# A change to a kernel

A Trainium2 kernel in Tile for eight cores. Each change is traced through the code before it is run; then its result is given, and at the end why.

## The inputs

From the reference program:

~~~python
kernel_name = 'mk_adaln_d1_jaxref_r8_9ac680'
_drawn_inputs = setup_float32
def setup_float32(seed: int=0):
    np.random.seed(seed)
    _w = jnp.asarray
    def _L0_attn_setup():
        import jax, jax.numpy as jnp
        import numpy as np
        B, S, D = (1, 512, 128)
        H, W = (16, 64)
        HD = D // H
        key = jax.random.key(0)
        k1, k2, k3 = jax.random.split(key, 3)
        x = jax.random.normal(k1, (B, S, D), dtype=jnp.float32)
        w_qkv = jax.random.normal(k2, (D, 3 * D), dtype=jnp.float32) * 0.02
        w_out = jax.random.normal(k3, (D, D), dtype=jnp.float32) * 0.02
        return {'x': x, 'w_qkv': w_qkv, 'w_out': w_out}
    _L0_attn_in = _L0_attn_setup()
    def _L0_ffn_setup():
        import jax, jax.numpy as jnp
        import numpy as np
        DIM = 128
        HID = 352
        E = 8
        TOPK = 2
        B, S = (4, 128)
        key = jax.random.key(0)
        k_x, k_g, k1, k2, k3 = jax.random.split(key, 5)
        scale_d = 1.0 / np.sqrt(DIM)
        scale_h = 1.0 / np.sqrt(HID)
        return {'x': jax.random.normal(k_x, (B, S, DIM), dtype=jnp.float32), 'Wg': jax.random.normal(k_g, (E, DIM), dtype=jnp.float32) * scale_d, 'W1': jax.random.normal(k1, (E, HID, DIM), dtype=jnp.float32) * scale_d, 'W3': jax.random.normal(k3, (E, HID, DIM), dtype=jnp.float32) * scale_d, 'W2': jax.random.normal(k2, (E, DIM, HID), dtype=jnp.float32) * scale_h}
    _L0_ffn_in = _L0_ffn_setup()
    _L0_c = _w((lambda *s: np.random.randn(*s).astype(np.float32) * 0.05)(8, 128))
    _L0_wmod = _w((lambda *s: np.random.randn(*s).astype(np.float32) * 0.05)(128, 6 * 128) * 128 ** (-0.5))
    _d = {'L0_attn_x': _L0_attn_in['x'], 'L0_attn_w_qkv': _L0_attn_in['w_qkv'], 'L0_attn_w_out': _L0_attn_in['w_out'], 'L0_ffn_Wg': _L0_ffn_in['Wg'], 'L0_ffn_W1': _L0_ffn_in['W1'], 'L0_ffn_W3': _L0_ffn_in['W3'], 'L0_ffn_W2': _L0_ffn_in['W2'], 'L0_c': _L0_c, 'L0_wmod': _L0_wmod}
    _x0 = _d['L0_attn_x']
    _d['L0_attn_x'] = jax.random.normal(jax.random.fold_in(jax.random.key(0), 1), (8, 256, 128), dtype=_x0.dtype)
    del _x0
    return _d
def setup_float32(seed=0):
    import zlib
    import numpy as np
    out = dict(_drawn_inputs(seed))
    spreads = {}
    factors = {'L0_attn_w_qkv': 8.0, 'L0_attn_w_out': 8.0}
    for name, (base, spread) in spreads.items():
        noise = np.random.default_rng([zlib.crc32(name.encode()), seed]).standard_normal(out[name].shape)
        drawn = base * np.exp(spread * noise) if base else spread * noise
        out[name] = jnp.asarray(drawn.astype(out[name].dtype))
    for name, factor in factors.items():
        out[name] = (out[name] * factor).astype(out[name].dtype)
    return out
def setup_inputs():
    return {k: jnp.asarray(v).astype(jnp.bfloat16) for k, v in setup_float32(0).items()}
~~~

## The kernel

This version passes the check below.

~~~python
import concourse.bass as bass
import concourse.tile as tile
from concourse import mybir
BF = mybir.dt.bfloat16
F32 = mybir.dt.float32
ALU = mybir.AluOpType
AF = mybir.ActivationFunctionType
ET = mybir.EngineType
SH = ("core_a", "core_b", "hbm")
NEG = -1e30
def input_shard_spec():
    return {
        "L0_attn_x": (SH, None, None),
        "L0_c": (SH, None),
        "L0_ffn_W1": (SH, None, None),
        "L0_ffn_W3": (SH, None, None),
        "L0_ffn_W2": (SH, None, None),
    }
def kernel(tc, ins, outs):
    with tc.sbuf_pool(name="sb", bufs=1) as sb, \
         tc.tile_pool(name="ps", bufs=1, space=bass.MemoryType.PSUM) as pp:
        with tc.manual_schedule(engines={ET.PE, ET.Activation, ET.DVE, ET.Pool}):
            emit(tc, sb, pp, ins, outs[0])
def emit(tc, sb, pp, ins, out_d):
    nc = tc.nc
    V, S, G, T = nc.vector, nc.scalar, nc.gpsimd, nc.tensor
    x_d, c_d, wmod_d = ins["L0_attn_x"], ins["L0_c"], ins["L0_wmod"]
    wqkv_d, wout_d, wg_d = ins["L0_attn_w_qkv"], ins["L0_attn_w_out"], ins["L0_ffn_Wg"]
    w1_d, w3_d, w2_d = ins["L0_ffn_W1"], ins["L0_ffn_W3"], ins["L0_ffn_W2"]
    GRP = [list(range(8))]
    def bank(tag, name, dt=F32):
        return pp.tile([128, 512 if dt == F32 else 1024], dt, name=name, tag=tag, bufs=1)
    def st(shape, dt, name):
        return sb.tile(shape, dt, name=name)
    def flat(a):
        return a.rearrange("p a b -> p (a b)")
    S.preload_act_table_set("natural_log_exp_and_others")
    x = st([128, 2, 128], BF, "x")
    nc.sync.dma_start(out=x[:], in_=x_d[0].rearrange("(t p) d -> p t d", p=128))
    ccol = st([128, 1], BF, "ccol")
    nc.sync.dma_start(out=ccol[:], in_=c_d[:, :].rearrange("o p -> p o"))
    wmod = st([128, 768], BF, "wmod")
    nc.sync.dma_start(out=wmod[:], in_=wmod_d[:, :])
    wqkv = st([128, 384], BF, "wqkv")
    nc.scalar.dma_start(out=wqkv[:], in_=wqkv_d[:, :])
    zb = st([128, 256], BF, "zb")
    V.memset(zb[:], 0.0)
    ident = st([128, 128], BF, "ident")
    V.memset(ident[:], 0.0)
    G.affine_select(out=ident[:], in_=ident[:], compare_op=ALU.not_equal, fill=1.0, base=0,
                    pattern=[[-1, 128]], channel_multiplier=1)
    mk = st([128, 2, 64], BF, "mk")
    V.memset(mk[:], 0.0)
    G.affine_select(out=mk[64:128], in_=mk[64:128], compare_op=ALU.is_ge, fill=NEG, base=0,
                    pattern=[[0, 2], [1, 64]], channel_multiplier=-1)
    mk0 = st([128, 2, 64], BF, "mk0")
    G.tensor_copy(out=mk0[:], in_=mk[:])
    G.memset(mk0[0:64, 0, :], NEG)
    w1r = st([128, 3, 128], BF, "w1r")
    w3r = st([128, 3, 128], BF, "w3r")
    w2r = st([128, 384], BF, "w2r")
    for wr_, wd in ((w1r, w1_d), (w3r, w3_d)):
        V.memset(wr_[96:128], 0.0)
        nc.sync.dma_start(out=wr_[0:117], in_=wd[0, 0:351].rearrange("(p c) d -> p c d", c=3))
    V.memset(w2r[:, 352:384], 0.0)
    nc.sync.dma_start(out=w2r[:, 0:352], in_=w2_d[0])
    for wr_, wd in ((w1r, w1_d), (w3r, w3_d)):
        nc.sync.dma_start(out=wr_[117:118, 0, :], in_=wd[0, 351:352])
    wout = st([128, 128], BF, "wout")
    nc.sync.dma_start(out=wout[:], in_=wout_d[:, :])
    wgr = st([8, 128], BF, "wgr")
    nc.sync.dma_start(out=wgr[:], in_=wg_d[:, :])
    eps = st([128, 1], F32, "eps")
    V.memset(eps[:], 1e-5)
    wqv = st([128, 4, 4, 32], BF, "wqv")
    V.memset(wqv[:], 0.0)
    hT = st([128, 320], BF, "hT")
    V.memset(hT[:, 0:64], 0.0)
    kT = st([128, 320], BF, "kT")
    V.memset(kT[:, 0:64], 0.0)
    om = st([128, 4, 32], BF, "om")
    V.memset(om[:], 0.0)
    for j in range(4):
        V.memset(om[:, j, 8 * j:8 * j + 8], 1.0)
    mhalf = st([128, 1], F32, "mhalf")
    V.memset(mhalf[:], -0.5)
    vm = st([128, 4, 4, 4, 32], BF, "vm")
    junk = bank("H", "junk")
    def warm(n, t=None):
        t = t or junk
        for _ in range(n):
            T.matmul(t[:, 0:256], lhsT=zb[:, 0:128], rhs=zb[:], start=True, stop=True)
    pt = st([128, 2, 4, 2, 4, 64], BF, "pt")
    SP = [[None] * 4, [None] * 4]
    def mask(p, g, tag):
        m = mk0 if p == 0 else mk
        SP[p][g] = bank(tag, "sp%d" % g)
        T.matmul(SP[p][g][:].rearrange("p (c j w) -> p c j w", c=2, j=4), lhsT=ident[:],
                 rhs=m[:].unsqueeze(2).to_broadcast([128, 2, 4, 64]), start=True, stop=False,
                 skip_group_check=True)
    warm(8)
    for g in range(4):
        mask(0, g, "ABCD"[g])
    st1 = st([128, 2, 6], F32, "st1")
    mv1 = st([128, 2, 2], F32, "mv1")
    xn1 = st([128, 2, 128], BF, "xn1")
    ec = st([128, 1], F32, "ec")
    e1 = st([128, 1], F32, "e1")
    er = st([128, 1], F32, "er")
    sc1 = st([128, 1], BF, "sc1")
    sc = st([128, 128], BF, "sc")
    l1 = st([128, 2], F32, "l1")
    r1 = st([128, 2], F32, "r1")
    S.activation(ec[:], ccol[:], AF.Exp, scale=-1.0)
    V.tensor_scalar(out=e1[:], in0=ec[:], scalar1=1.0, scalar2=None, op0=ALU.add)
    for t in range(2):
        V.bn_stats(out=st1[:, t, :], in_=x[:, t, :])
        V.bn_aggr(out=mv1[:, t, :], in_=st1[:, t, :])
        S.activation(l1[:, t:t + 1], mv1[:, t, 1:2], AF.Ln, bias=eps[:])
        S.activation(r1[:, t:t + 1], l1[:, t:t + 1], AF.Exp, scale=-0.5)
    V.reciprocal(out=er[:], in_=e1[:])
    V.tensor_tensor(out=sc1[:], in0=ccol[:], in1=er[:], op=ALU.mult)
    mps = bank("G", "mps")
    mcol = st([128, 4], F32, "mcol")
    for k, j in enumerate((0, 3, 1, 4)):
        T.matmul(mps[:, k:k + 1], lhsT=wmod[:, 128 * j:128 * j + 128], rhs=sc1[:], start=True, stop=True)
    xt = bank("E", "xt", BF)
    for t in range(2):
        V.tensor_scalar(out=xn1[:, t, :], in0=x[:, t, :], scalar1=mv1[:, t, 0:1], scalar2=r1[:, t:t + 1],
                        op0=ALU.subtract, op1=ALU.mult)
        T.transpose(xt[:, 128 * t:128 * t + 128], xn1[:, t, :], ident[:])
    S.copy(mcol[:, 0:2], mps[:, 0:2])
    S.activation(mcol[:, 2:4], mps[:, 2:4], AF.Identity, bias=1.0)
    V.tensor_scalar(out=hT[:, 64:192], in0=xt[:, 0:128], scalar1=mcol[:, 2:3], scalar2=mcol[:, 0:1],
                    op0=ALU.mult, op1=ALU.add)
    S.activation(hT[:, 192:320], xt[:, 128:256], AF.Identity, scale=mcol[:, 2:3], bias=mcol[:, 0:1])
    for j in range(4):
        G.tensor_copy(out=wqv[:, j, :, 8 * j:8 * j + 8],
                      in_=wqkv[:, 0:128].rearrange("p (g k) -> p g k", k=32)[:, :, 8 * j:8 * j + 8])
    G.tensor_tensor(out=sc[:], in0=ccol[:, 0:1].to_broadcast([128, 128]), in1=er[:, 0:1].to_broadcast([128, 128]),
                    op=ALU.mult)
    G.memset(vm[:, 0:2], 0.0)
    G.memset(vm[:, 2:4], 0.0)
    qv = st([128, 4, 256], BF, "qv")
    wloc = st([128, 3, 384], BF, "wloc")
    wall = st([128, 3, 8, 384], BF, "wall")
    w2v = w2r[:].rearrange("p (k c) -> p c k", c=3)
    wt01 = bank("F", "wt01", BF)
    def wt(i, o):
        T.transpose(o[:, 0:128], w1r[:, i, :], ident[:])
        T.transpose(o[:, 128:256], w3r[:, i, :], ident[:])
        T.transpose(o[:, 256:384], w2v[:, i, :], ident[:])
    kps = bank("H", "kps")
    def kq(t, qps):
        cs = slice(64 + 128 * t, 192 + 128 * t)
        T.matmul(kps[:, 128 * t:128 * t + 128], lhsT=wqkv[:, 128:256], rhs=hT[:, cs], start=True, stop=True)
        for j in range(4):
            T.matmul(qps[:, 128 * j:128 * j + 128], lhsT=wqv[:, j].rearrange("p g k -> p (g k)"), rhs=hT[:, cs],
                     start=True, stop=True)
    wt(1, wt01[:, 0:384])
    wt(2, wt01[:, 384:768])
    qps0 = bank("G", "qps0")
    kq(0, qps0)
    wt(0, xt[:, 256:640])
    V.tensor_copy(out=wloc[:, 1, :], in_=wt01[:, 0:384])
    S.copy(kT[:, 64:192], kps[:, 0:128])
    V.tensor_copy(out=qv[:, 0:2, 0:128], in_=qps0[:, 0:256].rearrange("p (j w) -> p j w", j=2))
    S.copy(qv[:, 2:4, 0:128], qps0[:, 256:512].rearrange("p (j w) -> p j w", j=2))
    V.tensor_copy(out=wloc[:, 2, :], in_=wt01[:, 384:768])
    qps1 = bank("F", "qps1")
    kq(1, qps1)
    S.copy(kT[:, 192:320], kps[:, 128:256])
    V.tensor_copy(out=wloc[:, 0, :], in_=xt[:, 256:640])
    CH = (1, 2, 0)
    with tc.collective(replica_groups=GRP, shared_outs=[wall[:]], sems=3) as cc:
        for k, i in enumerate(CH):
            cc.remote_dma_broadcast_einops(wall[:, i], wloc[:, i], remote_sem=cc.sems[k], repeat="R p f -> S p R f")
        for k, i in enumerate(CH):
            cc.wait_inc(cc.sems[k], 16, acquire=[wall[:, i]])
    qv4 = qv[:].rearrange("p j (c w) -> p j c w", w=64)
    atT = st([128, 2, 128], BF, "atT")
    rec = st([128, 2, 128], F32, "rec")
    def scores(p, gs):
        for ci in range(2):
            c = 2 * p + ci
            for g in gs:
                r = slice(32 * g, 32 * g + 32)
                T.matmul(SP[p][g][:, 256 * ci:256 * ci + 256].rearrange("p (j w) -> p j w", j=4),
                         lhsT=kT[r, 64 * c:64 * c + 128], rhs=qv4[r, :, c, :], start=False, stop=True,
                         skip_group_check=True)
    def exps(p, g):
        S.activation(pt[:, p, g].rearrange("p c j w -> p (c j w)"), SP[p][g][:], AF.Exp, scale=8.0 ** -0.5)
    def attend(p, av, gs):
        for j in range(4):
            for g in gs:
                T.matmul(av[32 * g:32 * g + 32, 128:256].rearrange("p (c w) -> p c w", c=2), lhsT=om[:, j, :],
                         rhs=pt[:, p, g, :, j, :], start=(j == 0), stop=(j == 3), skip_group_check=True,
                         tile_position=(0, 32 * g))
        for ci in range(2):
            for j in range(4):
                for g in gs:
                    T.matmul(av[32 * g:32 * g + 32, 64 * ci:64 * ci + 64], lhsT=vm[:, 2 * p + ci, j, g, :],
                             rhs=pt[:, p, g, ci, j, :], start=(j == 0), stop=(j == 3), skip_group_check=True,
                             tile_position=(0, 32 * g))
    scores(0, range(4))
    for g in range(4):
        exps(0, g)
    vps = bank("E", "vps")
    for c in range(4):
        T.matmul(vps[:, 128 * c:128 * c + 128], lhsT=hT[:, 64 * c:64 * c + 128], rhs=wqkv[:, 256:384],
                 start=True, stop=True)
    vsrc = vps[:].rearrange("p (c g k) -> p c g k", g=4, k=32)
    for j in range(4):
        V.tensor_copy(out=vm[:, :, j, :, 8 * j:8 * j + 8], in_=vsrc[:, :, :, 8 * j:8 * j + 8])
    V.tensor_copy(out=qv[:, :, 128:256], in_=qps1[:].rearrange("p (j w) -> p j w", j=4))
    mask(1, 0, "G")
    mask(1, 1, "H")
    gps = bank("F", "gps")
    T.matmul(gps[:, 0:128], lhsT=sc[:], rhs=wmod[:, 256:384], start=True, stop=True)
    T.matmul(gps[:, 128:256], lhsT=sc[:], rhs=wmod[:, 640:768], start=True, stop=True)
    sg = st([128, 256], F32, "sg")
    ab = st([128, 256], F32, "ab")
    gab = st([128, 256], F32, "gab")
    gb = st([128, 128], BF, "gb")
    woutg = st([128, 128], BF, "woutg")
    wgT = st([128, 8], BF, "wgT")
    V.tensor_scalar(out=sg[:], in0=gps[:, 0:256], scalar1=0.0, scalar2=0.5, op0=ALU.is_ge, op1=ALU.subtract)
    V.tensor_tensor(out=ab[:], in0=gps[:, 0:256], in1=sg[:], op=ALU.mult)
    V.scalar_tensor_tensor(out=gab[:], in0=ab[:], scalar=0.125, in1=sg[:], op0=ALU.max, op1=ALU.mult)
    V.scalar_tensor_tensor(out=woutg[:], in0=wout[:], scalar=4.0, in1=gab[:, 0:128], op0=ALU.mult, op1=ALU.mult)
    G.tensor_scalar(out=gb[:], in0=gab[:, 128:256], scalar1=4.0, scalar2=None, op0=ALU.mult)
    scores(1, (0, 1))
    mask(1, 2, "A")
    mask(1, 3, "B")
    scores(1, (2, 3))
    wgt_ps = bank("F", "wgt_ps", BF)
    T.transpose(wgt_ps[:, 0:8], wgr[:], ident[0:8, 0:8])
    av0 = bank("E", "av0")
    attend(0, av0, range(4))
    for g in range(4):
        exps(1, g)
    xn2 = st([128, 2, 128], BF, "xn2")
    h2T = st([128, 2, 128], BF, "h2T")
    xw = st([128, 2, 8, 128], BF, "xw")
    sm = [st([128, 64], F32, "sm%d" % t) for t in range(2)]
    wr = st([128, 2, 8], BF, "wr")
    lnd = st([128, 128], F32, "lnd")
    Y = [None, None]
    def out_proj(t, av, tag):
        if t == 0:
            V.reciprocal(out=rec[:, t, :], in_=av[:, 128:256])
        else:
            S.activation(lnd[:], av[:, 128:256], AF.Ln)
            S.activation(rec[:, t, :], lnd[:], AF.Exp, scale=-1.0)
        V.tensor_tensor(out=atT[:, t, :], in0=av[:, 0:128], in1=rec[:, t, :], op=ALU.mult)
        Y[t] = bank(tag, "y%d" % t)
        T.matmul(Y[t][:, 0:128], lhsT=ident[:], rhs=x[:, t, :], start=True, stop=False, skip_group_check=True)
        T.matmul(Y[t][:, 0:128], lhsT=atT[:, t, :], rhs=woutg[:], start=False, stop=True, skip_group_check=True)
    def ln2_stats(t):
        s = sm[t]
        V.bn_stats(out=s[:, 0:6], in_=Y[t][:, 0:128])
        V.bn_aggr(out=s[:, 8:10], in_=s[:, 0:6])
        if t == 0:
            S.activation(s[:, 10:11], s[:, 9:10], AF.Ln, bias=eps[:])
            S.activation(s[:, 11:12], s[:, 10:11], AF.Exp, scale=-0.5)
        else:
            G.tensor_tensor(out=s[:, 10:11], in0=s[:, 9:10], in1=eps[:], op=ALU.add)
            G.tensor_tensor(out=s[:, 11:12], in0=s[:, 10:11], in1=mhalf[:], op=ALU.pow)
    def ln2_apply(t, tag):
        s = sm[t]
        V.tensor_scalar(out=xn2[:, t, :], in0=Y[t][:, 0:128], scalar1=s[:, 8:9], scalar2=s[:, 11:12],
                        op0=ALU.subtract, op1=ALU.mult)
        xp = bank(tag, "xp", BF)
        T.transpose(xp[:, 0:128], xn2[:, t, :], ident[:])
        V.tensor_scalar(out=h2T[:, t, :], in0=xp[:, 0:128], scalar1=mcol[:, 3:4], scalar2=mcol[:, 1:2],
                        op0=ALU.mult, op1=ALU.add)
    def route(t, tag):
        s = sm[t]
        rp = bank(tag, "rp")
        T.matmul(rp[:, 0:8], lhsT=h2T[:, t, :], rhs=wgT[:], start=True, stop=True)
        V.max(out=s[:, 16:24], in_=rp[:, 0:8])
        S.activation(s[:, 24:25], s[:, 17:18], AF.Tanh, scale=-1.0, bias=s[:, 16:17])
        V.tensor_scalar(out=s[:, 40:48], in0=rp[:, 0:8], scalar1=s[:, 17:18], scalar2=0.5, op0=ALU.is_ge, op1=ALU.mult)
        V.scalar_tensor_tensor(out=s[:, 32:40], in0=rp[:, 0:8], scalar=s[:, 16:17], in1=s[:, 40:48], op0=ALU.is_ge,
                               op1=ALU.subtract)
        V.scalar_tensor_tensor(out=wr[:, t, :], in0=s[:, 32:40], scalar=s[:, 24:25], in1=s[:, 40:48], op0=ALU.mult,
                               op1=ALU.add)
    def weigh(t, i, tag):
        wp = bank(tag, "wp")
        for k in range(4):
            T.matmul(wp[:, 128 * k:128 * k + 128], lhsT=wr[:, t, 4 * i + k:4 * i + k + 1].to_broadcast([128, 128]),
                     rhs=ident[:], start=True, stop=True)
        V.tensor_tensor(out=xw[:, t, 4 * i:4 * i + 4, :], in0=wp[:].rearrange("p (e t) -> p e t", e=4),
                        in1=h2T[:, t, :].unsqueeze(1).to_broadcast([128, 4, 128]), op=ALU.mult)
    s1 = st([128, 2, 3, 8, 128], BF, "s1")
    gt = st([128, 2, 3, 8, 128], BF, "gt")
    w2g = st([128, 3, 8, 128], BF, "w2g")
    def scale_w2(i):
        G.tensor_tensor(out=w2g[:, i], in0=wall[:, i, :, 256:384], in1=gb[:].unsqueeze(1).to_broadcast([128, 8, 128]),
                        op=ALU.mult)
    def h1_stage(t, i, hf, tag):
        h1 = bank(tag, "h1")
        for k in range(4):
            T.matmul(h1[:, 128 * k:128 * k + 128], lhsT=wall[:, i, 4 * hf + k, 0:128], rhs=h2T[:, t, :],
                     start=True, stop=True)
        S.activation(flat(s1[:, t, i, 4 * hf:4 * hf + 4, :]), h1[:], AF.Silu)
    def h3_stage(t, i, hf, tag):
        h3 = bank(tag, "h3")
        for k in range(4):
            T.matmul(h3[:, 128 * k:128 * k + 128], lhsT=wall[:, i, 4 * hf + k, 128:256], rhs=xw[:, t, 4 * hf + k, :],
                     start=True, stop=True)
        V.tensor_tensor(out=flat(gt[:, t, i, 4 * hf:4 * hf + 4, :]), in0=h3[:],
                        in1=flat(s1[:, t, i, 4 * hf:4 * hf + 4, :]), op=ALU.mult)
    def y_stage(t, i, hf):
        for k in range(4):
            e = 4 * hf + k
            T.matmul(Y[t][:, 0:128], lhsT=gt[:, t, i, e, :], rhs=w2g[:, i, e, :], start=False, stop=True,
                     skip_group_check=True)
    ob = st([128, 2, 128], BF, "ob")
    allo = [st([128, 8, 128], BF, "allo%d" % t) for t in range(2)]
    units = [(i, hf) for i in CH for hf in range(2)]
    def finish(t):
        V.tensor_copy(out=ob[:, t, :], in_=Y[t][:, 0:128])
        with tc.collective(replica_groups=GRP, shared_outs=[allo[t][:]], sems=1) as cc:
            cc.remote_dma_broadcast_einops(flat(allo[t][:]), ob[:, t, :], remote_sem=cc.sems[0],
                                           repeat="R (a b) f -> S (R a) (b f)", sizes={"a": 16, "b": 8})
            cc.wait_inc(cc.sems[0], 16, acquire=[allo[t][:]])
        nc.sync.dma_start(out=out_d[:, 128 * t:128 * t + 128, :].rearrange("r (a b) d -> r a (b d)", a=16),
                          in_=flat(allo[t][:]))
    scale_w2(CH[0])
    out_proj(0, av0, "C")
    V.tensor_scalar(out=wgT[:], in0=wgt_ps[:, 0:8], scalar1=0.5, scalar2=None, op0=ALU.mult)
    ln2_stats(0)
    scale_w2(CH[1])
    av1 = bank("E", "av1")
    attend(1, av1, range(4))
    out_proj(1, av1, "D")
    S.preload_act_table_set("silu_and_others")
    ln2_apply(0, "F")
    h1 = iter("GHABGHABGHABGHAB")
    h3 = iter("EFEFEFEFEFEFEFEF")
    U = [(t, i, hf) for t in range(2) for i, hf in units]
    route(0, "G")
    h1_stage(*U[0], "H")
    h1_stage(*U[1], "A")
    ln2_stats(1)
    scale_w2(CH[2])
    weigh(0, 0, "E")
    h1_stage(*U[2], "B")
    weigh(0, 1, "F")
    ln2_apply(1, "G")
    n1 = 3
    HB = "GHAB"
    for k in range(12):
        if k == 1:
            route(1, "G")
        if k == 2:
            weigh(1, 0, "G")
        if k == 3:
            weigh(1, 1, "G")
        h3_stage(*U[k], "EF"[k % 2])
        if k + 3 < 12:
            h1_stage(*U[k + 3], "HAB"[(k + 3) % 3])
        if k >= 1:
            y_stage(*U[k - 1])
        if k == 7:
            finish(0)
    y_stage(*U[11])
    finish(1)
~~~

## The check

Each version is built for the chip and then run in the instruction-level simulator with its race detector on. The run must end, and the outputs must be finite and agree with the reference within bounds. A version can fail by a data race, a semaphore race, a deadlock, NaN or inf, wrong values, a read of memory that it has not written, or a refusal by the build. The simulator fills memory that was never written with NaN and refuses most reads of bytes that still belong to an earlier tile. Tile gives a tile its slot at its first write; tiles of one tag take their slots in the order in which the code first writes them, while other ready work may be reordered; a deadlock over slots is found when the kernel is built.

## Change 1, to the kernel above

~~~diff
--- before.py
+++ after.py
@@ -99,8 +99,9 @@
                  rhs=m[:].unsqueeze(2).to_broadcast([128, 2, 4, 64]), start=True, stop=False,
                  skip_group_check=True)
     warm(8)
-    for g in range(4):
-        mask(0, g, "ABCD"[g])
+    for g in range(3):
+        mask(0, g, "ABC"[g])
+    warm(4)
     st1 = st([128, 2, 6], F32, "st1")
     mv1 = st([128, 2, 2], F32, "mv1")
     xn1 = st([128, 2, 128], BF, "xn1")
@@ -112,25 +113,29 @@
     l1 = st([128, 2], F32, "l1")
     r1 = st([128, 2], F32, "r1")
     S.activation(ec[:], ccol[:], AF.Exp, scale=-1.0)
-    V.tensor_scalar(out=e1[:], in0=ec[:], scalar1=1.0, scalar2=None, op0=ALU.add)
+    V.bn_stats(out=st1[:, 0, :], in_=x[:, 0, :])
+    V.bn_stats(out=st1[:, 1, :], in_=x[:, 1, :])
     for t in range(2):
-        V.bn_stats(out=st1[:, t, :], in_=x[:, t, :])
         V.bn_aggr(out=mv1[:, t, :], in_=st1[:, t, :])
         S.activation(l1[:, t:t + 1], mv1[:, t, 1:2], AF.Ln, bias=eps[:])
         S.activation(r1[:, t:t + 1], l1[:, t:t + 1], AF.Exp, scale=-0.5)
-    V.reciprocal(out=er[:], in_=e1[:])
-    V.tensor_tensor(out=sc1[:], in0=ccol[:], in1=er[:], op=ALU.mult)
+    V.tensor_scalar(out=e1[:], in0=ec[:], scalar1=1.0, scalar2=None, op0=ALU.add)
     mps = bank("G", "mps")
     mcol = st([128, 4], F32, "mcol")
+    xt = bank("E", "xt", BF)
+    for t in range(2):
+        if t == 0:
+            V.reciprocal(out=er[:], in_=e1[:])
+            V.tensor_tensor(out=sc1[:], in0=ccol[:], in1=er[:], op=ALU.mult)
+        V.tensor_scalar(out=xn1[:, t, :], in0=x[:, t, :], scalar1=mv1[:, t, 0:1], scalar2=r1[:, t:t + 1],
+                        op0=ALU.subtract, op1=ALU.mult)
     for k, j in enumerate((0, 3, 1, 4)):
         T.matmul(mps[:, k:k + 1], lhsT=wmod[:, 128 * j:128 * j + 128], rhs=sc1[:], start=True, stop=True)
-    xt = bank("E", "xt", BF)
-    for t in range(2):
-        V.tensor_scalar(out=xn1[:, t, :], in0=x[:, t, :], scalar1=mv1[:, t, 0:1], scalar2=r1[:, t:t + 1],
-                        op0=ALU.subtract, op1=ALU.mult)
-        T.transpose(xt[:, 128 * t:128 * t + 128], xn1[:, t, :], ident[:])
+    T.transpose(xt[:, 0:128], xn1[:, 0, :], ident[:])
     S.copy(mcol[:, 0:2], mps[:, 0:2])
     S.activation(mcol[:, 2:4], mps[:, 2:4], AF.Identity, bias=1.0)
+    warm(1)
+    T.transpose(xt[:, 128:256], xn1[:, 1, :], ident[:])
     V.tensor_scalar(out=hT[:, 64:192], in0=xt[:, 0:128], scalar1=mcol[:, 2:3], scalar2=mcol[:, 0:1],
                     op0=ALU.mult, op1=ALU.add)
     S.activation(hT[:, 192:320], xt[:, 128:256], AF.Identity, scale=mcol[:, 2:3], bias=mcol[:, 0:1])
@@ -145,32 +150,38 @@
     wloc = st([128, 3, 384], BF, "wloc")
     wall = st([128, 3, 8, 384], BF, "wall")
     w2v = w2r[:].rearrange("p (k c) -> p c k", c=3)
-    wt01 = bank("F", "wt01", BF)
     def wt(i, o):
         T.transpose(o[:, 0:128], w1r[:, i, :], ident[:])
         T.transpose(o[:, 128:256], w3r[:, i, :], ident[:])
         T.transpose(o[:, 256:384], w2v[:, i, :], ident[:])
+    def kproj(t):
+        T.matmul(kps[:, 128 * t:128 * t + 128], lhsT=wqkv[:, 128:256], rhs=hT[:, 64 + 128 * t:192 + 128 * t],
+                 start=True, stop=True)
+    def qproj(t, qps):
+        for j in range(4):
+            T.matmul(qps[:, 128 * j:128 * j + 128], lhsT=wqv[:, j].rearrange("p g k -> p (g k)"),
+                     rhs=hT[:, 64 + 128 * t:192 + 128 * t], start=True, stop=True)
+    wtA = bank("D", "wtA", BF)
+    wt(1, wtA[:, 0:384])
+    V.tensor_copy(out=wloc[:, 1, :], in_=wtA[:, 0:384])
+    qps0 = bank("G", "qps0")
     kps = bank("H", "kps")
-    def kq(t, qps):
-        cs = slice(64 + 128 * t, 192 + 128 * t)
-        T.matmul(kps[:, 128 * t:128 * t + 128], lhsT=wqkv[:, 128:256], rhs=hT[:, cs], start=True, stop=True)
-        for j in range(4):
-            T.matmul(qps[:, 128 * j:128 * j + 128], lhsT=wqv[:, j].rearrange("p g k -> p (g k)"), rhs=hT[:, cs],
-                     start=True, stop=True)
-    wt(1, wt01[:, 0:384])
-    wt(2, wt01[:, 384:768])
-    qps0 = bank("G", "qps0")
-    kq(0, qps0)
-    wt(0, xt[:, 256:640])
-    V.tensor_copy(out=wloc[:, 1, :], in_=wt01[:, 0:384])
+    kproj(0)
+    qproj(0, qps0)
+    kproj(1)
+    qps1 = bank("E", "qps1")
+    qproj(1, qps1)
     S.copy(kT[:, 64:192], kps[:, 0:128])
     V.tensor_copy(out=qv[:, 0:2, 0:128], in_=qps0[:, 0:256].rearrange("p (j w) -> p j w", j=2))
     S.copy(qv[:, 2:4, 0:128], qps0[:, 256:512].rearrange("p (j w) -> p j w", j=2))
-    V.tensor_copy(out=wloc[:, 2, :], in_=wt01[:, 384:768])
-    qps1 = bank("F", "qps1")
-    kq(1, qps1)
     S.copy(kT[:, 192:320], kps[:, 128:256])
-    V.tensor_copy(out=wloc[:, 0, :], in_=xt[:, 256:640])
+    wtB = bank("F", "wtB", BF)
+    wt(2, wtB[:, 0:384])
+    wt(0, wtB[:, 384:768])
+    mask(0, 3, "D")
+    V.tensor_copy(out=qv[:, :, 128:256], in_=qps1[:].rearrange("p (j w) -> p j w", j=4))
+    V.tensor_copy(out=wloc[:, 2, :], in_=wtB[:, 0:384])
+    V.tensor_copy(out=wloc[:, 0, :], in_=wtB[:, 384:768])
     CH = (1, 2, 0)
     with tc.collective(replica_groups=GRP, shared_outs=[wall[:]], sems=3) as cc:
         for k, i in enumerate(CH):
@@ -203,42 +214,44 @@
                              rhs=pt[:, p, g, ci, j, :], start=(j == 0), stop=(j == 3), skip_group_check=True,
                              tile_position=(0, 32 * g))
     scores(0, range(4))
-    for g in range(4):
-        exps(0, g)
-    vps = bank("E", "vps")
+    vps = bank("F", "vps")
     for c in range(4):
         T.matmul(vps[:, 128 * c:128 * c + 128], lhsT=hT[:, 64 * c:64 * c + 128], rhs=wqkv[:, 256:384],
                  start=True, stop=True)
+    for g in range(4):
+        exps(0, g)
     vsrc = vps[:].rearrange("p (c g k) -> p c g k", g=4, k=32)
     for j in range(4):
         V.tensor_copy(out=vm[:, :, j, :, 8 * j:8 * j + 8], in_=vsrc[:, :, :, 8 * j:8 * j + 8])
-    V.tensor_copy(out=qv[:, :, 128:256], in_=qps1[:].rearrange("p (j w) -> p j w", j=4))
     mask(1, 0, "G")
-    mask(1, 1, "H")
-    gps = bank("F", "gps")
-    T.matmul(gps[:, 0:128], lhsT=sc[:], rhs=wmod[:, 256:384], start=True, stop=True)
-    T.matmul(gps[:, 128:256], lhsT=sc[:], rhs=wmod[:, 640:768], start=True, stop=True)
+    T.matmul(kps[:, 256:384], lhsT=sc[:], rhs=wmod[:, 256:384], start=True, stop=True)
+    T.matmul(kps[:, 384:512], lhsT=sc[:], rhs=wmod[:, 640:768], start=True, stop=True)
+    gps = kps[:, 256:512]
     sg = st([128, 256], F32, "sg")
     ab = st([128, 256], F32, "ab")
     gab = st([128, 256], F32, "gab")
     gb = st([128, 128], BF, "gb")
     woutg = st([128, 128], BF, "woutg")
     wgT = st([128, 8], BF, "wgT")
-    V.tensor_scalar(out=sg[:], in0=gps[:, 0:256], scalar1=0.0, scalar2=0.5, op0=ALU.is_ge, op1=ALU.subtract)
-    V.tensor_tensor(out=ab[:], in0=gps[:, 0:256], in1=sg[:], op=ALU.mult)
+    V.tensor_scalar(out=sg[:], in0=gps, scalar1=0.0, scalar2=0.5, op0=ALU.is_ge, op1=ALU.subtract)
+    V.tensor_tensor(out=ab[:], in0=gps, in1=sg[:], op=ALU.mult)
     V.scalar_tensor_tensor(out=gab[:], in0=ab[:], scalar=0.125, in1=sg[:], op0=ALU.max, op1=ALU.mult)
     V.scalar_tensor_tensor(out=woutg[:], in0=wout[:], scalar=4.0, in1=gab[:, 0:128], op0=ALU.mult, op1=ALU.mult)
     G.tensor_scalar(out=gb[:], in0=gab[:, 128:256], scalar1=4.0, scalar2=None, op0=ALU.mult)
+    mask(1, 1, "A")
     scores(1, (0, 1))
-    mask(1, 2, "A")
-    mask(1, 3, "B")
+    mask(1, 2, "B")
+    mask(1, 3, "C")
     scores(1, (2, 3))
     wgt_ps = bank("F", "wgt_ps", BF)
     T.transpose(wgt_ps[:, 0:8], wgr[:], ident[0:8, 0:8])
     av0 = bank("E", "av0")
     attend(0, av0, range(4))
+    junk2 = bank("D", "junk2")
+    warm(6, junk2)
     for g in range(4):
         exps(1, g)
+    V.tensor_scalar(out=wgT[:], in0=wgt_ps[:, 0:8], scalar1=0.5, scalar2=None, op0=ALU.mult)
     xn2 = st([128, 2, 128], BF, "xn2")
     h2T = st([128, 2, 128], BF, "h2T")
     xw = st([128, 2, 8, 128], BF, "xw")
@@ -256,9 +269,10 @@
         Y[t] = bank(tag, "y%d" % t)
         T.matmul(Y[t][:, 0:128], lhsT=ident[:], rhs=x[:, t, :], start=True, stop=False, skip_group_check=True)
         T.matmul(Y[t][:, 0:128], lhsT=atT[:, t, :], rhs=woutg[:], start=False, stop=True, skip_group_check=True)
-    def ln2_stats(t):
+    def ln2_bn(t):
+        V.bn_stats(out=sm[t][:, 0:6], in_=Y[t][:, 0:128])
+    def ln2_ag(t):
         s = sm[t]
-        V.bn_stats(out=s[:, 0:6], in_=Y[t][:, 0:128])
         V.bn_aggr(out=s[:, 8:10], in_=s[:, 0:6])
         if t == 0:
             S.activation(s[:, 10:11], s[:, 9:10], AF.Ln, bias=eps[:])
@@ -266,23 +280,31 @@
         else:
             G.tensor_tensor(out=s[:, 10:11], in0=s[:, 9:10], in1=eps[:], op=ALU.add)
             G.tensor_tensor(out=s[:, 11:12], in0=s[:, 10:11], in1=mhalf[:], op=ALU.pow)
-    def ln2_apply(t, tag):
+    def ln2_xn(t):
         s = sm[t]
         V.tensor_scalar(out=xn2[:, t, :], in0=Y[t][:, 0:128], scalar1=s[:, 8:9], scalar2=s[:, 11:12],
                         op0=ALU.subtract, op1=ALU.mult)
+    def ln2_tr(t, tag):
         xp = bank(tag, "xp", BF)
         T.transpose(xp[:, 0:128], xn2[:, t, :], ident[:])
-        V.tensor_scalar(out=h2T[:, t, :], in0=xp[:, 0:128], scalar1=mcol[:, 3:4], scalar2=mcol[:, 1:2],
-                        op0=ALU.mult, op1=ALU.add)
+        if t == 0:
+            V.tensor_scalar(out=h2T[:, t, :], in0=xp[:, 0:128], scalar1=mcol[:, 3:4], scalar2=mcol[:, 1:2],
+                            op0=ALU.mult, op1=ALU.add)
+        else:
+            S.activation(h2T[:, t, :], xp[:, 0:128], AF.Identity, scale=mcol[:, 3:4], bias=mcol[:, 1:2])
     def route(t, tag):
         s = sm[t]
         rp = bank(tag, "rp")
         T.matmul(rp[:, 0:8], lhsT=h2T[:, t, :], rhs=wgT[:], start=True, stop=True)
         V.max(out=s[:, 16:24], in_=rp[:, 0:8])
         S.activation(s[:, 24:25], s[:, 17:18], AF.Tanh, scale=-1.0, bias=s[:, 16:17])
+        if t == 0:
+            ln2_bn(1)
         V.tensor_scalar(out=s[:, 40:48], in0=rp[:, 0:8], scalar1=s[:, 17:18], scalar2=0.5, op0=ALU.is_ge, op1=ALU.mult)
         V.scalar_tensor_tensor(out=s[:, 32:40], in0=rp[:, 0:8], scalar=s[:, 16:17], in1=s[:, 40:48], op0=ALU.is_ge,
                                op1=ALU.subtract)
+        if t == 0:
+            ln2_ag(1)
         V.scalar_tensor_tensor(out=wr[:, t, :], in0=s[:, 32:40], scalar=s[:, 24:25], in1=s[:, 40:48], op0=ALU.mult,
                                op1=ALU.add)
     def weigh(t, i, tag):
@@ -295,22 +317,28 @@
     s1 = st([128, 2, 3, 8, 128], BF, "s1")
     gt = st([128, 2, 3, 8, 128], BF, "gt")
     w2g = st([128, 3, 8, 128], BF, "w2g")
-    def scale_w2(i):
-        G.tensor_tensor(out=w2g[:, i], in0=wall[:, i, :, 256:384], in1=gb[:].unsqueeze(1).to_broadcast([128, 8, 128]),
-                        op=ALU.mult)
+    h3s = st([128, 2, 2, 512], BF, "h3s")
+    def scale_w2(i, hf):
+        G.tensor_tensor(out=w2g[:, i, 4 * hf:4 * hf + 4], in0=wall[:, i, 4 * hf:4 * hf + 4, 256:384],
+                        in1=gb[:].unsqueeze(1).to_broadcast([128, 4, 128]), op=ALU.mult)
     def h1_stage(t, i, hf, tag):
         h1 = bank(tag, "h1")
         for k in range(4):
             T.matmul(h1[:, 128 * k:128 * k + 128], lhsT=wall[:, i, 4 * hf + k, 0:128], rhs=h2T[:, t, :],
                      start=True, stop=True)
         S.activation(flat(s1[:, t, i, 4 * hf:4 * hf + 4, :]), h1[:], AF.Silu)
-    def h3_stage(t, i, hf, tag):
+    def h3_stage(t, i, hf, tag, pool):
         h3 = bank(tag, "h3")
         for k in range(4):
             T.matmul(h3[:, 128 * k:128 * k + 128], lhsT=wall[:, i, 4 * hf + k, 128:256], rhs=xw[:, t, 4 * hf + k, :],
                      start=True, stop=True)
-        V.tensor_tensor(out=flat(gt[:, t, i, 4 * hf:4 * hf + 4, :]), in0=h3[:],
-                        in1=flat(s1[:, t, i, 4 * hf:4 * hf + 4, :]), op=ALU.mult)
+        if pool:
+            S.copy(h3s[:, t, i % 2], h3[:])
+            G.tensor_tensor(out=flat(gt[:, t, i, 4 * hf:4 * hf + 4, :]), in0=h3s[:, t, i % 2],
+                            in1=flat(s1[:, t, i, 4 * hf:4 * hf + 4, :]), op=ALU.mult)
+        else:
+            V.tensor_tensor(out=flat(gt[:, t, i, 4 * hf:4 * hf + 4, :]), in0=h3[:],
+                            in1=flat(s1[:, t, i, 4 * hf:4 * hf + 4, :]), op=ALU.mult)
     def y_stage(t, i, hf):
         for k in range(4):
             e = 4 * hf + k
@@ -318,52 +346,79 @@
                      skip_group_check=True)
     ob = st([128, 2, 128], BF, "ob")
     allo = [st([128, 8, 128], BF, "allo%d" % t) for t in range(2)]
-    units = [(i, hf) for i in CH for hf in range(2)]
+    units = [(i, hf) for hf in range(2) for i in CH]
     def finish(t):
-        V.tensor_copy(out=ob[:, t, :], in_=Y[t][:, 0:128])
+        S.copy(ob[:, t, :], Y[t][:, 0:128])
         with tc.collective(replica_groups=GRP, shared_outs=[allo[t][:]], sems=1) as cc:
             cc.remote_dma_broadcast_einops(flat(allo[t][:]), ob[:, t, :], remote_sem=cc.sems[0],
                                            repeat="R (a b) f -> S (R a) (b f)", sizes={"a": 16, "b": 8})
             cc.wait_inc(cc.sems[0], 16, acquire=[allo[t][:]])
         nc.sync.dma_start(out=out_d[:, 128 * t:128 * t + 128, :].rearrange("r (a b) d -> r a (b d)", a=16),
                           in_=flat(allo[t][:]))
-    scale_w2(CH[0])
-    out_proj(0, av0, "C")
-    V.tensor_scalar(out=wgT[:], in0=wgt_ps[:, 0:8], scalar1=0.5, scalar2=None, op0=ALU.mult)
-    ln2_stats(0)
-    scale_w2(CH[1])
+    for i in CH:
+        scale_w2(i, 0)
+    out_proj(0, av0, "H")
+    ln2_bn(0)
+    ln2_ag(0)
     av1 = bank("E", "av1")
     attend(1, av1, range(4))
+    ln2_xn(0)
+    ln2_tr(0, "F")
     out_proj(1, av1, "D")
     S.preload_act_table_set("silu_and_others")
-    ln2_apply(0, "F")
-    h1 = iter("GHABGHABGHABGHAB")
-    h3 = iter("EFEFEFEFEFEFEFEF")
     U = [(t, i, hf) for t in range(2) for i, hf in units]
+    off = (3, 5, 7, 9)
+    def H1(k):
+        h1_stage(*U[k], "ABC"[k % 3])
+    def H3(k):
+        h3_stage(*U[k], "EF"[k % 2], k in off)
+    def Yk(k):
+        y_stage(*U[k])
     route(0, "G")
-    h1_stage(*U[0], "H")
-    h1_stage(*U[1], "A")
-    ln2_stats(1)
-    scale_w2(CH[2])
+    H1(0)
+    H1(1)
     weigh(0, 0, "E")
-    h1_stage(*U[2], "B")
-    weigh(0, 1, "F")
-    ln2_apply(1, "G")
-    n1 = 3
-    HB = "GHAB"
-    for k in range(12):
-        if k == 1:
-            route(1, "G")
-        if k == 2:
-            weigh(1, 0, "G")
-        if k == 3:
-            weigh(1, 1, "G")
-        h3_stage(*U[k], "EF"[k % 2])
-        if k + 3 < 12:
-            h1_stage(*U[k + 3], "HAB"[(k + 3) % 3])
-        if k >= 1:
-            y_stage(*U[k - 1])
-        if k == 7:
-            finish(0)
-    y_stage(*U[11])
+    H1(2)
+    ln2_xn(1)
+    H3(0)
+    ln2_tr(1, "G")
+    H3(1)
+    weigh(0, 1, "G")
+    for i in CH:
+        scale_w2(i, 1)
+    H1(3)
+    H3(2)
+    Yk(0)
+    route(1, "G")
+    H1(4)
+    H3(3)
+    Yk(1)
+    H1(5)
+    H3(4)
+    Yk(2)
+    weigh(1, 0, "G")
+    H1(6)
+    H3(5)
+    Yk(4)
+    H1(7)
+    H3(6)
+    Yk(3)
+    weigh(1, 1, "G")
+    H1(8)
+    H3(7)
+    Yk(5)
+    finish(0)
+    H1(9)
+    H3(8)
+    Yk(6)
+    H1(10)
+    H3(9)
+    Yk(8)
+    H1(11)
+    H3(10)
+    Yk(7)
+    H3(11)
+    Yk(10)
+    Yk(9)
+    Yk(11)
     finish(1)
~~~

### Trace

1. Inventory by hunk.
   - Masks 0 to 2 of pass 0 stay on banks A, B, C. `warm(4)` is added on `junk` (H).
   - The first layer norm and `er`/`sc1` are reordered on DVE. The `mps` matmuls (G) move after them, and `warm(1)` goes between the two `xt` transposes (E).
   - `kq` splits into `kproj`/`qproj`. New tiles are `wtA` (D) and `wtB` (F). `qps1` moves to E and mask 3 goes to D after `wtA`.
   - `vps` moves to F. The gate matmuls go into `kps[:, 256:512]`, pass-1 masks use G, A, B, C, `junk2` is on D, and `wgT` is computed earlier.
   - `ln2` is split into pieces, with parts for t=1 inside `route(0)`. `h2T` for t=1 moves to ScalarE.
   - `scale_w2` works by halves. New `h3s` feeds a Pool product for k in `off`.
   - `units` is reordered, Y0 moves to H, `ob` is copied by ScalarE, and the loop is unrolled by hand.

2. First norm. DVE now runs `bn_stats` 0 and 1, `bn_aggr` 0 and 1, `e1`, `er`, `sc1`, `xn1` 0 and 1. Could an operand be read before its writer? `e1` needs `ec`, ScalarE's first activation; `xn1[:, t]` needs `r1[:, t:t+1]`, whose Ln and Exp follow that `bn_aggr`. `mps` reads `sc1`, written earlier in the code. Pool's later read of `er` also follows its writer. No name moves ahead of its bytes.

3. Bank H at the start. `junk` is used by `warm(8)`, `warm(4)`, `warm(1)`; `kps` is first written by `kproj(0)`, after all three on PE. `kps` is bound before `kproj(0)` is called, so the closure resolves. The old tile has no later access.

4. Projections.
   - `qps1` takes E from `xt`, whose readers are the two `hT` writes, on DVE and ScalarE. Both precede `qproj(1)`, and `hT` itself is an input of `kproj(0)`, so PE waits on them anyway.
   - `wtA` is the first tile on D; its reader `wloc[:, 1, :]` comes before `mask(0, 3, "D")`.
   - `wtB` is the first tile on F and reaches column 768 of 1024 bf16 columns: 1536 bytes of 2048.
   - `kproj(1)` starts a group in the bank holding `kps[:, 0:128]`. Does that damage the first half? By the Trainium skill's PSUM page, a first matmul clears bits and not data, and the first half is already complete.

5. Attention, pass 0. `scores(0, ...)` adds to masks on A, B, C, D with `start=False`. Has anything cleared the bits between mask and scores? After `mask(0, 3, "D")` nothing else targets D; A to C are untouched since their masks. `vps` takes F after `wloc[:, 2]` and `wloc[:, 0]` are copied; those DVE copies wait only for earlier PE work. The accumulation holds.

6. Gates in `kps`. The two matmuls fill columns 256:384 and 384:512 with `start=True`, and `gps = kps[:, 256:512]` reads exactly those 256. The `kT` copies took columns 0:256 earlier. `sc` is written by Pool before `vm`'s memsets. Each DVE operation has only one PSUM tensor input. Fully written before read.

7. Attention, pass 1. G passes from `qps0` to sp0. A, B and C pass from sp0, sp1 and sp2 of pass 0 to sp1, sp2 and sp3 of pass 1, after `exps(0, 0)`, `exps(0, 1)` and `exps(0, 2)`. Is there a circle? Those exps need only `scores(0, ...)`, earlier on PE. `junk2` on D waits for `exps(0, 3)`, likewise earlier. The mask on G sees no other G matmul before its scores. `qv[:, :, 128:256]` is written before `scores(1, ...)`. No circle forms.

8. Output projections.
   - Y0 takes H after `sg` and `ab` have read `kps`. `av1` takes E after `av0`'s two DVE readers. xp(0) takes F after `wgT`, which now stands before `out_proj(0, ...)` on DVE.
   - Y1 takes D after `junk2`, which has writers only. H and D appear in no later tag: h1 uses A, B, C; h3 uses E, F; `weigh`, `route` and xp use E, F, G. So no later `first_mm` clears a Y group's bits.

9. `route(0)` calls `ln2_bn(1)` and `ln2_ag(1)`. `Y[1]` was bound by `out_proj(1, av1, "D")` before that, and `sm[1]` exists. The aggregate goes to two Pool operations on SBUF, queued behind three half-size `scale_w2`. `ln2_xn(1)` follows on DVE. Does DVE wait on something DVE must still do? Pool needs `gb`, whose source `gab` was computed earlier on DVE, and `wall` from the collective, whose `wloc` inputs were copied long before. Nothing leads back.

10. Bank G in the tail: sp0, rp(0), xp(1), wp(0,1), rp(1), wp(1,0), wp(1,1). xp(1) is released by ScalarE's Identity into `h2T[:, 1]`, queued after `H1(2)`; its transpose needs `xn2[:, 1]`, already ahead on DVE. Then `weigh(0, 1, "G")` writes `xw[:, 0, 4:8]`. E runs wp(0,0), H3(0), H3(2) and on; F runs xp(0), H3(1), H3(3) and on. Every predecessor's reader comes earlier in the code.

11. Units are now (1,0), (2,0), (0,0), (1,1), (2,1), (0,1) for each t.
   - First trips: H3(0), H3(1) and H3(2) use experts 0 to 3, needing only `weigh(0, 0)`.
   - Middle: H3(3) uses experts 4 to 7, after `weigh(0, 1)`. H3(6) is (1,1,0), after `weigh(1, 0)`; H3(9) is (1,1,1), after `weigh(1, 1)`.
   - Each H1(k) precedes its H3(k); H1(6) follows the write of `h2T[:, 1]`.
   - Last: H3(11) is (1,0,1) on F, through DVE since 11 is not in `off`.

12. Pool products. `h3s[:, t, i % 2]` for k=3, 5, 7, 9 gives slots (0,1), (0,0), (1,0), (1,1): four distinct ones, so no overwrite. ScalarE reads PSUM and Pool sees SBUF only, which respects the skill's rule that GpSimd cannot touch PSUM. Shapes are [128, 512] on all sides, all bf16. The added rounding of h3 is of bf16 size. `h3s` takes 4096 bytes per partition, small growth.

13. Is any Y term lost or doubled? For t=0 the calls are 0, 1, 2, 4, 3, 5, then `finish(0)`; for t=1 they are 6, 8, 7, 10, 9, 11, then `finish(1)`. All twelve occur once. Yk(3) waits for Pool's k=3 product, Yk(9) for k=9. `w2g` second halves come from `scale_w2(i, 1)`, before Yk(4), the first reader of experts 4 to 7.

14. `finish(0)` between Pool products: could a wait there hang Pool? The engine that carries `cc.wait_inc` is not printed. Even if it were Pool, `ob` needs Yk(5), whose product is queued before the wait on every core; k=9 comes after and feeds only t=1. No core's broadcast depends on it. The semaphore calls are unchanged.

15. Activation tables. After `silu_and_others`, ScalarE runs Silu, Tanh, Identity and copies. Tanh already ran there; the skill says cheap functions such as copy and identity appear in every set. The last Ln and Exp, in `out_proj(1, ...)`, precede the preload.

16. Weighing. No step leaves a fault. The riskiest new access is the gate result in `kps[:, 256:512]`, sharing H with k and then yielding to Y0; it is closed by the earlier `kT` copies and by `sg`/`ab` being read before `out_proj(0, av0, "H")`. The forecast is that the run ends with values inside the bounds.

Verdict before the run: it passes the check (chance of passing: 88 in 100).

### Result

The version passed the check.

## Why change 1 passed

A near version read memory that it had not written, or went out of bounds:

~~~text
concourse.bass_interp.WorkerFailure: Worker process crashed during simulation: 1 (exit code 1), 2 (exit code 1), 4 (exit code 1), 5 (exit code 1), 7 (exit code 1), 8 (exit code 1)
Worker 1 raised RuntimeError: Attempt to read data for sbuf tensor wloc_224 (id: 39) accessed memory that's uninitialized
(The other workers' errors are in this exception's `raised`, and on stderr.)
~~~

From that version to this one (the hunks that bear on the fault; 10 others are left out):

~~~diff
--- before.py
+++ after.py
@@ -179,5 +180,7 @@
     wt(0, wtB[:, 384:768])
     mask(0, 3, "D")
+    V.tensor_copy(out=qv[:, :, 128:256], in_=qps1[:].rearrange("p (j w) -> p j w", j=4))
     V.tensor_copy(out=wloc[:, 2, :], in_=wtB[:, 0:384])
+    V.tensor_copy(out=wloc[:, 0, :], in_=wtB[:, 384:768])
     CH = (1, 2, 0)
     with tc.collective(replica_groups=GRP, shared_outs=[wall[:]], sems=3) as cc:
@@ -211,22 +214,18 @@
                              rhs=pt[:, p, g, ci, j, :], start=(j == 0), stop=(j == 3), skip_group_check=True,
                              tile_position=(0, 32 * g))
-    vps = bank("E", "vps")
+    scores(0, range(4))
+    vps = bank("F", "vps")
     for c in range(4):
         T.matmul(vps[:, 128 * c:128 * c + 128], lhsT=hT[:, 64 * c:64 * c + 128], rhs=wqkv[:, 256:384],
                  start=True, stop=True)
-    scores(0, range(4))
     for g in range(4):
         exps(0, g)
     vsrc = vps[:].rearrange("p (c g k) -> p c g k", g=4, k=32)
-    V.tensor_copy(out=wloc[:, 0, :], in_=wtB[:, 384:768])
     for j in range(4):
         V.tensor_copy(out=vm[:, :, j, :, 8 * j:8 * j + 8], in_=vsrc[:, :, :, 8 * j:8 * j + 8])
+    mask(1, 0, "G")
     T.matmul(kps[:, 256:384], lhsT=sc[:], rhs=wmod[:, 256:384], start=True, stop=True)
     T.matmul(kps[:, 384:512], lhsT=sc[:], rhs=wmod[:, 640:768], start=True, stop=True)
     gps = kps[:, 256:512]
-    qps1 = bank("F", "qps1")
-    qproj(1, qps1)
-    mask(1, 0, "G")
-    V.tensor_copy(out=qv[:, :, 128:256], in_=qps1[:].rearrange("p (j w) -> p j w", j=4))
     sg = st([128, 256], F32, "sg")
     ab = st([128, 256], F32, "ab")
~~~

The place most easily broken is the source of the weight broadcast. `cc.remote_dma_broadcast_einops(wall[:, i], wloc[:, i], ...)` runs for `CH = (1, 2, 0)`, so all three slices of `wloc` must have a writer earlier in the code. Slice 1 is copied from `wtA`, slice 2 from `wtB[:, 0:384]`. Slice 0 is kept right by `V.tensor_copy(out=wloc[:, 0, :], in_=wtB[:, 384:768])`, which stands just above `CH`.

The near version had that same copy after the `exps(0, g)` loop, below the collective. Tile draws a read-after-write edge from an earlier writer to a later reader. With the copy traced later, the send had no writer of slice 0 to wait for, and the copy became a write after a read. The message names `wloc` and "accessed memory that's uninitialized". It does not print the slice, but only slice 0 lacked a writer there. The rule comes from Tile's dependency tracking in code order, and the message agrees with it.

`vps` on F also fits: its first write follows both `wtB` copies in the code. The other moved pieces keep writer before reader: `qv[:, :, 128:256]` before `scores(1, ...)`, `h2T[:, 1]` before `H1(6)`, and the `w2g` second halves before `Yk(4)`.

On a chip. No chip run of this version is shown, and a pass in the simulator leaves that open.

The trace in hindsight. The forecast was right, but the access that mattered got half a sentence: step 9 says the "`wloc` inputs were copied long before", without quoting the slice 0 copy against the broadcast. Step 16 names the gate result in `kps` as riskiest instead.

Step 4 is false where it says "`hT` itself is an input of `kproj(0)`, so PE waits on them anyway". `kproj(0)` reads `hT[:, 64:192]`, DVE's write; ScalarE's `hT[:, 192:320]` is first read by `kproj(1)`, which still precedes `qproj(1)`.

The other counts hold: 1536 bytes, four `h3s` slots, 4096 bytes, twelve Y terms. Step 14 left open which engine carries `cc.wait_inc`; by default that call executes nothing and holds no engine, so its doubt about Pool falls away.

To carry over. When a change moves copies around a collective, check for each slice the broadcast loop sends that its writer stands earlier in the code, since a copy placed below the send gives it nothing to wait for.
